# A change to a kernel

A Trainium2 kernel in raw Bass. Each change is traced through the code before it is run; then its result is given, and at the end why.

## The inputs

The reference program's inputs, by name, type and shape:

~~~text
x: float32 [100000, 128]
src: int32 [25000]
dst: int32 [25000]
edge_attr_50: float32 [25000, 50]
edge_weight: float32 [25000]
L0_gnn_W_n2m: float32 [128, 64]
L0_gnn_W_edge: float32 [50, 64]
L0_gnn_W_q: float32 [64, 64]
L0_gnn_b_q: float32 [64]
L0_gnn_W_k: float32 [64, 64]
L0_gnn_b_k: float32 [64]
L0_gnn_W_v: float32 [64, 64]
L0_gnn_b_v: float32 [64]
L0_gnn_W_e: float32 [64, 64]
L0_gnn_W_skip: float32 [64, 64]
L0_gnn_b_skip: float32 [64]
L0_gnn_W_beta: float32 [192, 1]
L0_gnn_W_m2n: float32 [64, 128]
L1_gnn_w1: float32 [128, 128]
L1_gnn_w2: float32 [128, 128]
L1_gnn_b: float32 [128]
~~~

## The kernel

This version passes the check below. Parts that the changes do not touch are left out, as marked.

~~~python
from contextlib import ExitStack
import concourse.bass as bass
from concourse import mybir
F32 = mybir.dt.float32
BF16 = mybir.dt.bfloat16
I32 = mybir.dt.int32
ALU = mybir.AluOpType
ACT = mybir.ActivationFunctionType
AX_X = mybir.AxisListType.X
P = 128
D = 128
DM = 64
R = 50
H = 4
C = DM // H
NJ = 4
GN = NJ * P
U = 4
EPS = 1e-5
TOP = 88.0
FAR = 1e38
NZ = 3
NP = 1
QSCALE = 1.0 / C ** 0.5
def wait(eng, sem, value):
    if not (isinstance(value, int) and value <= 0):
        eng.wait_ge(sem, value)
def live(k, lag, n):
    return not isinstance(k, int) or 0 <= k - lag < n
def back(k, u, it, lag):
    return k - lag, (u - lag) % U, it + (u - lag) // U
def uses(n, slot):
    return -(-(n - slot) // U)
def run_steps(eng, n, lag, step):
    first, whole = max(1, -(-lag // U)), (n - 1) // U
    for k in range(first * U):
        step(k, k % U, k // U)
    with eng.Fori(first, whole) as it:
        for u in range(U):
            step(it * U + u, u, it)
    for k in range(whole * U, n + lag):
        step(k, k % U, k // U)
def gnn_kernel(nc, x, xT, src, dst, ea, eaT, ew, w_n2mT, w_edgeT, w_q, b_q, w_k, b_k, w_v, b_v,
               w_e, w_skip, b_skip, w_beta, w_m2n, w_1, w_2, b_1, out):
    N = x.shape[0]
    E = src.shape[1]
    T = -(-E // (P * U)) * U
    EP = P * T
    G = -(-N // (GN * U)) * U
    assert G == T and G * GN - N < GN and EP - E < T
    VLAST = T - (EP - E)
    T2 = T // 2
    T4 = T // NJ
    G1 = T2 // 2
    GC = G1 + 8
    UV = 12
    h_tab = nc.dram_tensor("h_tab", (N, D), F32, kind="Internal").ap()
    h_two = nc.dram_tensor("h_two", (GC * GN, D), F32, kind="Internal").ap()
    hd_scr = nc.dram_tensor("hd_scr", (T2, P, 2 * D), F32, kind="Internal").ap()
    dst_tab = nc.dram_tensor("dst_s", (EP + 2, 1), I32, kind="Internal").ap()
    ea_s = nc.dram_tensor("ea_s", (EP, R), F32, kind="Internal").ap()
    ea_t = ea_s.rearrange("(p t) r -> p t r", p=P)
    eaT_s = nc.dram_tensor("eaT_s", (T2, R, 2 * P), F32, kind="Internal").ap()
    src_tab = nc.dram_tensor("src_s", (E, 1), I32, kind="Internal").ap()
    ew_tab = nc.dram_tensor("ew_s", (E, 1), F32, kind="Internal").ap()
    dst_s, src_s, ew_s = (tab.rearrange("n a -> a n") for tab in (dst_tab, src_tab, ew_tab))
    with ExitStack() as ctx:
        def sb(name, shape, dt=F32):
            return ctx.enter_context(nc.sbuf_tensor(name, shape, dt))
        def sem(name):
            return ctx.enter_context(nc.semaphore(name))
        pt = ctx.enter_context(nc.psum_tensor("pt", [P, 2, 512], F32))
        pk = ctx.enter_context(nc.psum_tensor("pk", [P, 2, 512], F32))
        pd = ctx.enter_context(nc.psum_tensor("pd", [P, 2, NJ, 256], F32))
# ... lines 75 to 78 left out
        agg = xdT_all
# ... lines 80 to 82 left out
        def scan_part(first, n):
            return scan_buf[:, H * first:H * (first + n)].rearrange("p (h t) -> p h t", h=H)
# ... lines 85 to 93 left out
        ew_t = sb("ew_t", [P, T])
        gidx = sb("gidx", [P, T, 2], I32)
        sidx = sb("sidx", [P, T], I32)
        ring_a = sb("ring_a", [P, U, D])
        ring_b = sb("ring_b", [P, U, D])
        pair = sb("pair", [P, 2, 2 * D])
        carg = pair[:, 0, 0:D]
        ea_in = sb("ea_in", [P, 1, R])
        q_sb = sb("q_sb", [P, 2, DM])
        prod = sb("prod", [P, 2, DM])
        o3 = sb("o3", [P, 2, 2 * DM])
        xg = sb("xg", [P, U, GN])
        hd_own = sb("hd_own", [P, 2 * D])
        hd2 = [ring_a[:, 0:2, :].rearrange("p a f -> p (a f)"), ring_a[:, 2:4, :].rearrange("p a f -> p (a f)"),
               ring_b[:, 2:4, :].rearrange("p a f -> p (a f)"), hd_own[:, :]]
        stats_b = sb("stats_b", [P, U, 2, 3])
        lv_b = sb("lv_b", [P, U, 2])
        rs_b = sb("rs_b", [P, U, 2])
        nb_b = sb("nb_b", [P, U, 2])
        xgT = scan_buf[:, 0:U * GN].rearrange("p (u n) -> p u n", u=U)
        hpre = sb("hpre", [P, U, GN])
        hpre_b = scan_buf[:, 2 * GN:4 * GN].rearrange("p (u n) -> p u n", u=U)
        hout_own = sb("hout", [P, 2, GN])
        hout = [hout_own[:, 0, :], hout_own[:, 1, :],
                scan_buf[:, U * GN:(U + 1) * GN], scan_buf[:, (U + 1) * GN:(U + 2) * GN]]
        idx2 = sb("idx2", [P, U, 2], I32)
# ... lines 120 to 126 left out
        def rs_of(ju, i):
            return rs[:, ju, i // 2, i % 2:i % 2 + 1]
        def nb_of(ju, i):
            return nb[:, ju, i // 2, i % 2:i % 2 + 1]
        def mean_of(ju, i):
            return stats[:, ju, i // 2, i % 2, 1:2]
        ident = sb("ident", [P, P])
# ... lines 134 to 137 left out
        r_o = sb("r_o", [P, 2, 2 * D + 1])
        r_c = sb("r_c", [DM, D + 1])
        ones3 = sb("ones3", [P, P], BF16)
# ... lines 141 to 144 left out
        bias_z4 = bias3[:, 2 * D + 1:3 * D + 1].rearrange("p (a n) -> p a n", a=1).to_broadcast([P, NJ, D])
# ... lines 146 to 166 left out
        CH = EP // 8
# ... lines 168 to 183 left out
        S = {n: sem(n) for n in (
            "w_in", "fill_e", "pad_in", "ea_cp", "z_cp", "edge_in", "edge_in2", "padded", "id0", "id1", "fills", "gp_fill", "wprod", "wcopy",
            "rows", "r_o", "rows_in", "dsteps", "issued", "drops", "drop_in", "checked", "ordered",
            "g_all", "g_iota", "g_rank", "ranked", "g_one", "g_ea", "g_out", "g_back", "g_turn",
            "t_a", "xsT_a", "kv_a", "q_a", "v_a", "pr_a", "al_a",
            "mm_d1", "cl_d1", "em_d1", "ep_d1", "be_d1", "pre_d1", "bn_d1", "lv_d1", "rs_d1", "nb_d1", "na_d1",
            "sc", "sc_pe", "sc_act",
            "os_b1", "t_b1", "oT_b1", "mm_b1", "cl_b1", "em_b1", "xb_b1", "ep_b1", "be_b1", "pre_b1", "bn_b1",
            "lv_b1", "rs_b1", "h_b1", "na_b1",
            "h_cp", "agg_b2", "run_b2", "t_d2", "hT_d2", "mm_d2", "u_d2", "bn_d2", "lv_d2", "rs_d2", "out_d2", "na_d2",
            "ag_c", "t_c", "tc_c", "mm_c", "u_c", "bn_c", "lv_c", "rs_c", "z_c")}
        ring = {n: [sem(f"{n}{u}") for u in range(U)] for n in (
            "xs_in", "xd_in", "ea_in", "xg_in", "xgT_in", "h_st",
            "hd_st", "h_sc", "hs_in", "hg_in", "z_st", "hd_in", "z_sc")}
        last = T // U * 16
        n0 = N - GN
        def node0(g):
            return n0 if isinstance(g, int) and g == G - 1 else g * GN
        def rows_of(tab, g):
            b = node0(g)
            if isinstance(b, int):
                return tab[b:b + GN, :].rearrange("(p j) f -> p (j f)", j=NJ)
            return tab[bass.ds(b, GN), :].rearrange("(p j) f -> p (j f)", j=NJ)
        def store_group(eng, tab, st, j, ju):
            if isinstance(j, int) and j == G - 1:
                for q in range(U):
                    eng.wait_ge(ring[st][q], last - (16 if q == ju else 0))
            eng.dma_start(rows_of(tab, j), hout[ju]).then_inc(ring[st][ju], 16)
        val_row = val[:, :, :, :].rearrange("p h c t -> p (h c t)")
        hv_in = [sem(f"hv_in{i}") for i in range(UV)]
        def h_rows(g):
            if g < G1:
                return xg[:, g % U, :]
            i = (g - G1) % UV
            return val_row[:, i * GN:(i + 1) * GN]
        def h_sem(g):
            return ring["hg_in"][g % U] if g < G1 else hv_in[(g - G1) % UV]
        def h_uses(g):
            return 16 * (g // U + 1) if g < G1 else 16 * ((g - G1) // UV + 1)
        def bank_of(g):
            return (g - G1 + 1) % 2 if g >= G1 else 0
        block = ctx.enter_context(nc.Block())
        @block.sync
        def _(sp):
# ... lines 228 to 239 left out
            sp.dma_start(ew_t[0:P - 1, :], ew[0:1, 0:(P - 1) * T].rearrange("a (p t) -> (a p) t", t=T))\
                .then_inc(S["edge_in"], 16)
            sp.dma_start(ew_t[P - 1:P, 0:VLAST], ew[0:1, (P - 1) * T:E]).then_inc(S["edge_in"], 16)
            sp.wait_ge(S["drops"], 1)
            sp.dma_start(drop_row, drop_p).then_inc(S["drop_in"], 16)
            sp.wait_ge(S["rows"], 1)
            for i in range(3):
                sp.dma_start(bias3[i:i + 1, :], brow_b[0:1, i, :]).then_inc(S["rows_in"], 16)
            sp.wait_ge(S["r_o"], 1)
            sp.dma_start(r_o[DM:P, 1, :], r_o[0:DM, 0, :]).then_inc(S["rows_in"], 16)
            sp.wait_ge(S["ea_cp"], 16)
            sp.wait_ge(S["ordered"], 1)
            def step_a(k, u, it):
                if live(k, 0, T):
                    if u % 2 == 0:
                        wait(sp, S["kv_a"], k - 2)
                        sp.dma_start(pair[0:R, u // 2, :], eaT_s[k // 2, :, :] if isinstance(k, int)
                                     else eaT_s[bass.ds(it * 2 + u // 2, 1), :, :].rearrange("a r n -> (a r) n"))\
                            .then_inc(ring["ea_in"][u // 2], 16)
                    wait(sp, S["pre_d1"], k - U + 1)
                    sp.dma_start(xg[:, u, :], rows_of(x, k)).then_inc(ring["xg_in"][u], 16)
                    wait(sp, S["mm_d1"], k - U + 1)
                    sp.dma_start(xgT[:, u, :], xT[k, :, :] if isinstance(k, int)
                                 else xT[bass.ds(k, 1), :, :].rearrange("a p n -> (a p) n"))\
                        .then_inc(ring["xgT_in"][u], 16)
                if live(k, 2 * U, T):
                    j, ju, _ = back(k, u, it, 2 * U)
                    wait(sp, S["na_d1"], j + 1)
                    store_group(sp, h_tab, "h_st", j, ju)
            run_steps(sp, T, 2 * U, step_a)
            for q in range(U):
                sp.wait_ge(ring["h_st"][q], last)
            def load_h(g):
                if U <= g < G1:
                    sp.wait_ge(S["u_d2"], g - U + 1)
                elif g >= G1 + UV:
                    sp.wait_ge(S["u_d2"], g - UV + 1)
                if g == G1:
                    sp.wait_ge(S["os_b1"], T2)
                if g == GC:
                    for q in range(U):
                        sp.wait_ge(ring["h_sc"][q], 32 * uses(T2, q))
                sp.dma_start(h_rows(g), rows_of(h_two if g < GC else h_tab, g)).then_inc(h_sem(g), 16)
            for g in range(GC):
                sp.dma_start(rows_of(h_two, g), rows_of(h_tab, g)).then_inc(S["h_cp"], 16)
            sp.wait_ge(S["h_cp"], 16 * GC)
            sp.wait_ge(S["mm_d1"], G)
# ... lines 287 to 289 left out
            for s in range(T2 + 5):
                j, g = s - 5, s // 2 + 2
                if j >= 0:
                    sp.wait_ge(S["h_b1"], j + 1)
                    sp.wait_ge(S["na_b1"], j + 1)
                    sp.dma_start(hd_scr[j, :, :], hd2[j % U]).then_inc(ring["hd_st"][j % U], 16)
                if s % 2 == 1 and U <= g < G1:
                    load_h(g)
            for g in range(G1, G):
                load_h(g)
            for q in range(U):
                sp.wait_ge(ring["hd_st"][q], 16 * uses(T2, q))
            for q in range(T4):
                u = q % U
                if q >= U:
                    sp.wait_ge(S["u_c"], q - U + 1)
                sp.dma_start(xg[:, u, :].rearrange("p (a n) -> p a n", a=2),
                             hd_scr[2 * q:2 * q + 2, :, :].rearrange("a p n -> p a n"))\
                    .then_inc(ring["hd_in"][u], 16)
            for q in range(U):
                sp.wait_ge(ring["z_st"][q], last)
                sp.wait_ge(ring["z_sc"][q], NJ * 16 * uses(T4, q))
        @block.gpsimd
        def _(gp):
            gp.memset(ident[:, :], 0.0).then_inc(S["id0"], 1)
            gp.wait_ge(S["id0"], 1)
            gp.affine_select(out=ident[:, :], in_=ident[:, :], compare_op=ALU.not_equal, fill=1.0, base=0,
# ... lines 317 to 319 left out
            with gp.If(unsorted > 0):
                gp.wait_ge(S["z_cp"], 16)
                gp.wait_ge(S["ea_cp"], 16)
                gp.dma_start(dst_all.bitcast(I32), dst_s[0:1, 1:EP + 1].to_broadcast([P, EP])).then_inc(S["g_all"], 16)
                gp.iota(jrow.bitcast(I32), [[1, CH]], base=0, channel_multiplier=0).then_inc(S["g_iota"], 1)
                gp.iota(eidx.bitcast(I32), [[1, T]], base=0, channel_multiplier=T).then_inc(S["g_iota"], 1)
                gp.memset(ea_in[:, 0, :], 0.0).then_inc(S["g_one"], 1)
                gp.wait_ge(S["g_one"], 1)
                gp.wait_ge(S["ranked"], 1)
# ... lines 329 to 358 left out
                gp.dma_start(ew_t[0:P - 1, :], ew_s[0:1, 0:(P - 1) * T].rearrange("a (p t) -> (a p) t", t=T))\
                    .then_inc(S["g_back"], 16)
                gp.dma_start(ew_t[P - 1:P, 0:VLAST], ew_s[0:1, (P - 1) * T:E]).then_inc(S["g_back"], 16)
                for i, shift in enumerate((1, 0, 2)):
                    gp.dma_start(d_int[i], dst_s[0:1, shift:shift + EP].rearrange("a (p t) -> (a p) t", t=T))\
                        .then_inc(S["g_back"], 16)
                with gp.Fori(0, T2) as q:
                    for i in range(2):
# ... lines 367 to 369 left out
                        gp.dma_start(eaT_s[bass.ds(q, 1), :, i * P:(i + 1) * P].rearrange("a r p -> p (a r)"),
                                     ea_in[:, 0, :], allow_slow_non_contiguous=True).then_inc(S["g_turn"], 16)
                        gp.wait_ge(S["g_turn"], q * 64 + (32 * i + 32))
                gp.wait_ge(S["g_back"], 7 * 16)
# ... lines 374 to 376 left out
            for k in range(T):
# ... lines 378 to 380 left out
                gp.indirect_dma_start(out=ring_a[:, u, :], out_offset=None, in_=x[:, :],
                                      in_offset=bass.IndirectOffsetOnAxis(ap=gidx[:, k, 0:1], axis=0))\
                    .then_inc(ring["xs_in"][u], 16)
                gp.indirect_dma_start(out=ring_b[:, u, :], out_offset=None, in_=x[:, :],
                                      in_offset=bass.IndirectOffsetOnAxis(ap=gidx[:, k, 1:2], axis=0))\
                    .then_inc(ring["xd_in"][u], 16)
            for q in range(U):
                gp.wait_ge(ring["h_st"][q], last)
            gp.wait_ge(S["h_cp"], 16 * GC)
            for k in range(T2):
                u = k % U
                gp.wait_ge(S["h_b1"], k + 1)
                gp.wait_ge(S["na_b1"], k + 1)
                for i in range(2):
                    gp.indirect_dma_start(out=h_tab[:, :],
                                          out_offset=bass.IndirectOffsetOnAxis(ap=sidx[:, 2 * k + i:2 * k + i + 1], axis=0),
                                          in_=hd2[u][:, i * D:(i + 1) * D], in_offset=None, bounds_check=top_row,
                                          oob_is_err=False).then_inc(ring["h_sc"][u], 16)
            for q in range(U):
                gp.wait_ge(ring["h_sc"][q], 32 * uses(T2, q))
            gp.wait_ge(S["t_a"], T)
            gp.wait_ge(S["mm_b1"], T2)
            for q in range(U):
                gp.wait_ge(ring["hd_st"][q], 16 * uses(T2, q))
            for k in range(T + 3):
                if k < T:
                    u = k % U
                    if k >= U:
                        gp.wait_ge(S["agg_b2"], k - U + 1)
                    gp.indirect_dma_start(out=ring_a[:, u, :], out_offset=None, in_=h_tab[:, :],
                                          in_offset=bass.IndirectOffsetOnAxis(ap=gidx[:, k, 0:1], axis=0))\
                        .then_inc(ring["hs_in"][u], 16)
                j = k - 3
                if j >= 0:
                    gp.wait_ge(ring["hs_in"][j % U], 16 * (j // U + 1))
                    gp.tensor_tensor(agg[:, j, :], ring_a[:, j % U, :], ew_t[:, j:j + 1].to_broadcast([P, D]),
                                     ALU.mult).then_inc(S["agg_b2"], 1)
            for q in range(U):
                gp.wait_ge(ring["z_st"][q], last)
                gp.wait_ge(ring["hs_in"][q], last)
            for k in range(T):
                q, i = k // NJ, k % NJ
                if i == 0:
                    gp.wait_ge(S["z_c"], q + 1)
                gp.indirect_dma_start(out=out[:, :],
                                      out_offset=bass.IndirectOffsetOnAxis(ap=sidx[:, k:k + 1], axis=0),
                                      in_=hout[q % U][:, i * D:(i + 1) * D], in_offset=None, bounds_check=top_row,
                                      oob_is_err=False).then_inc(ring["z_sc"][q % U], 16)
        @block.tensor
        def _(pe):
            pe.wait_ge(S["w_in"], 16 * 16)
            pe.matmul(pk[:, 0, 0:3 * DM], n2mT, kvq_w, start=True, stop=True).then_inc(S["wprod"], 1)
            pe.matmul(pk[0:R, 1, 0:DM], edgeT, e_w, start=True, stop=True).then_inc(S["wprod"], 1)
            pe.matmul(pt[0:DM, 0, 0:P], skip_w, n2mT, start=True, stop=True).then_inc(S["wprod"], 1)
            pe.wait_ge(S["wcopy"], 2)
            pe.matmul(pt[:, 1, 0:D + 1], wnsT, r_c[:, :], start=True, stop=True).then_inc(S["wprod"], 1)
            pe.matmul(pd[0:1, 0, 0, 0:D + 1], bskip, r_c[:, :], start=True, stop=True).then_inc(S["wprod"], 1)
            pe.wait_ge(S["wcopy"], 5)
            pe.wait_ge(S["rows_in"], 4 * 16)
            pe.wait_ge(S["id1"], 1)
            for k in range(T + 1):
                if k > 0:
                    j = k - 1
                    pe.wait_ge(S["xsT_a"], j + 1)
                    pe.wait_ge(ring["ea_in"][j // 2 % 2], 16 * (j // 4 + 1))
                    if j > 1:
                        pe.wait_ge(S["v_a"], j - 1)
# ... lines 448 to 453 left out
                if k < T:
                    u = k % U
                    pe.wait_ge(ring["xs_in"][u], 16 * (k // U + 1))
                    pe.wait_ge(ring["xd_in"][u], 16 * (k // U + 1))
                    if k > 1:
                        pe.wait_ge(S["xsT_a"], k - 1)
                    pe.transpose(pt[:, u % 2, 0:P], ring_b[:, u, :], ident[:, :])
                    pe.transpose(pt[:, u % 2, P:2 * P], ring_a[:, u, :], ident[:, :]).then_inc(S["t_a"], 1)
                    pe.wait_ge(ring["xgT_in"][u], 16 * (k // U + 1))
                    if k > 1:
                        pe.wait_ge(S["pre_d1"], k - 1)
                    for b in range(2):
                        pe.matmul(pd[:, u % 2, 2 * b:2 * b + 2, 0:D + 1], ones3[:, :], bias_x2,
                                  start=True, stop=False)
                        for j in (2 * b, 2 * b + 1):
                            mm = pe.matmul(pd[:, u % 2, j, 0:D + 1], xgT[:, u, j * P:(j + 1) * P], w_sx[:, 0:D + 1],
                                           start=False, stop=j % 2 == 1)
                    mm.then_inc(S["mm_d1"], 1)
            pe.wait_ge(S["sc"], 1)
            pe.transpose(pt[0:H, 0, 0:P], sum_a[:, 0:H], ident[:, :])
            pe.transpose(pt[0:H, 0, P:2 * P], sum_b[:, 0:H], ident[:, :]).then_inc(S["sc_pe"], 1)
            pe.wait_ge(S["sc"], 2)
            pe.transpose(pt[:, 1, 0:H], cumT[0:H, 0:P], ident[0:H, 0:H]).then_inc(S["sc_pe"], 1)
            pe.wait_ge(S["sc"], 4)
            pe.transpose(pt[0:DM + H, 0, 0:P], sum_a[:, 0:DM + H], ident[:, :])
            pe.transpose(pt[0:DM + H, 0, P:2 * P], sum_b[:, 0:DM + H], ident[:, :]).then_inc(S["sc_pe"], 1)
            pe.wait_ge(S["sc"], 5)
            pe.transpose(pt[:, 1, 0:DM + H], cumT[0:DM + H, 0:P], ident[0:DM + H, 0:DM + H]).then_inc(S["sc_pe"], 1)
            pe.wait_ge(S["sc"], 6)
            def b1_turn(k):
                pe.wait_ge(S["os_b1"], k + 1)
                if k > 0:
                    pe.wait_ge(S["oT_b1"], k)
                pe.transpose(pt[:, 1, 0:P], o3[:, k % 2, :], ident[:, :]).then_inc(S["t_b1"], 1)
            def b1_product(j):
                pe.wait_ge(S["oT_b1"], j + 1)
                if j > 1:
                    pe.wait_ge(S["pre_b1"], j - 1)
                for i in range(2):
                    o = pd_bank[:, j % 2, i, 0:2 * D + 1]
                    pe.matmul(o, ones3[:, :], bias3[:, 0:2 * D + 1], start=True, stop=False)
                    pe.matmul(o, xdT_all[:, 2 * j + i, :], w_sx[:, :], start=False, stop=False)
                    mm = pe.matmul(o, ring_b[:, j % 2, :], r_o[:, i, :], start=False, stop=True)
                mm.then_inc(S["mm_b1"], 1)
            def d2_turn(g):
                pe.wait_ge(h_sem(g), h_uses(g))
                if g == G1:
                    pe.wait_ge(S["oT_b1"], T2)
                elif 0 < g <= G1 + 1:
                    pe.wait_ge(S["hT_d2"], g if g < G1 else g - 1)
                elif g > 0:
                    pe.wait_ge(S["hT_d2"], g - 1)
                for i in range(NJ):
                    mm = pe.transpose(pt[:, bank_of(g), i * P:(i + 1) * P], h_rows(g)[:, i * D:(i + 1) * D], ident[:, :])
                mm.then_inc(S["t_d2"], 1)
            def d2_product(g):
                pe.wait_ge(S["hT_d2"], g + 1)
                if g > 1:
                    pe.wait_ge(S["u_d2"], g - 1)
                pe.matmul(pk[:, g % 2, :].rearrange("p (j f) -> p j f", j=NJ), ones3[:, :], bias_z4,
                          start=True, stop=False)
                for i in range(NJ):
                    mm = pe.matmul(pk[:, g % 2, i * D:(i + 1) * D], xgT[:, g % 2, i * P:(i + 1) * P],
                                   w1_sb[:, :], start=False, stop=i == NJ - 1)
                mm.then_inc(S["mm_d2"], 1)
            b1_turn(0)
            for s in range(T2):
                if s + 1 < T2:
                    b1_turn(s + 1)
                b1_product(s)
                if s % 2 == 0:
                    d2_turn(s // 2)
                    if s > 0:
                        d2_product(s // 2 - 1)
            for g in range(G1, G + 1):
                if g < G:
                    d2_turn(g)
                d2_product(g - 1)
            pe.wait_ge(S["u_d2"], G)
            pe.wait_ge(S["sc"], 7)
            pe.transpose(pt[:, 0, 0:P], sum_a, ident[:, :])
            pe.transpose(pt[:, 0, P:2 * P], sum_b, ident[:, :]).then_inc(S["sc_pe"], 1)
            pe.wait_ge(S["sc"], 8)
            pe.transpose(pt[:, 1, 0:D], cumT[:, 0:P], ident[:, :]).then_inc(S["sc_pe"], 1)
            for k in range(T4 + 1):
                if k < T4:
                    u = k % 2
                    pe.wait_ge(ring["hd_in"][k % U], 16 * (k // U + 1))
                    if k > 1:
                        pe.wait_ge(S["tc_c"], k - 1)
                    for i in range(NJ):
                        pe.transpose(pd_bank[:, u, 0, i * P:(i + 1) * P], xg[:, k % U, i * D:(i + 1) * D], ident[:, :])
                    pe.wait_ge(S["ag_c"], k + 1)
                    for i in range(NJ):
                        mm = pe.transpose(pd_bank[:, u, 1, i * P:(i + 1) * P], agg[:, NJ * k + i, :], ident[:, :])
                    mm.then_inc(S["t_c"], 1)
                if k > 0:
                    j = k - 1
                    pe.wait_ge(S["tc_c"], j + 1)
                    if j > 1:
                        pe.wait_ge(S["u_c"], j - 1)
                    pe.matmul(pk[:, j % 2, :].rearrange("p (j f) -> p j f", j=NJ), ones3[:, :], bias_z4,
                              start=True, stop=False)
                    for i in range(NJ):
                        o = pk[:, j % 2, i * D:(i + 1) * D]
                        pe.matmul(o, xgT[:, j % 2, i * P:(i + 1) * P], w1_sb[:, :], start=False, stop=False)
                        mm = pe.matmul(o, xgT[:, 2 + j % 2, i * P:(i + 1) * P], w2_sb[:, :], start=False,
                                       stop=i == NJ - 1)
                    mm.then_inc(S["mm_c"], 1)
        def inv_std(act, spread, per, log_v, r, mv_sem, lv_sem, rs_sem, j):
            wait(act, mv_sem, j + 1)
            act.activation(log_v, spread, ACT.Ln, bias=eps_c[:, 0:1], scale=per).then_inc(lv_sem, 1)
            wait(act, lv_sem, j + 1)
            act.activation(r, log_v, ACT.Exp, scale=-0.5).then_inc(rs_sem, 1)
        def exp_minus(act, e, logit, cl_sem, em_sem, j):
            act.activation(e, logit, ACT.Relu, bias=top_c[:, 0:1]).then_inc(cl_sem, 1)
            wait(act, cl_sem, j + 1)
            act.activation(e, e, ACT.Exp, bias=top_c[:, 0:1], scale=-1.0).then_inc(em_sem, 1)
        eps_c = sb("eps_c", [P, 1])
        top_c = sb("top_c", [P, 1])
        @block.scalar
        def _(act):
# ... lines 576 to 594 left out
            act.wait_ge(S["wprod"], 3)
            act.activation(wnsT, pt[0:DM, 0, 0:P], ACT.Copy).then_inc(S["wcopy"], 1)
            act.wait_ge(S["wprod"], 4)
            act.activation(w_sx[:, 0:D + 1], pt[:, 1, 0:D + 1], ACT.Copy).then_inc(S["wcopy"], 1)
            act.wait_ge(S["id1"], 1)
            act.activation(w_sx[:, D + 1:2 * D + 1], ident[:, :], ACT.Copy).then_inc(S["wcopy"], 1)
            def scale_rows(ju, n, first=0):
                for i in range(first, n):
                    ins = act.activation(hout[ju][:, i * D:(i + 1) * D], hpre[:, ju, i * D:(i + 1) * D],
                                         ACT.Identity, bias=nb_of(ju, i), scale=rs_of(ju, i))
                return ins
            act.wait_ge(S["z_cp"], 16)
            def step_a(k, u, it):
                if live(k, 1, T):
                    j, ju, _ = back(k, u, it, 1)
                    wait(act, S["kv_a"], j + 1)
                    wait(act, S["pr_a"], j - 1)
                    kv = pk[:, ju % 2, DM:2 * DM].rearrange("p (h c) -> p h c", h=H)
                    vo = val[:, :, :, j] if isinstance(j, int) else \
                        val[:, :, :, bass.ds(j, 1)].rearrange("p h c a -> p h (c a)")
                    act.activation(vo, kv, ACT.Copy).then_inc(S["v_a"], 1)
                    act.activation(q_sb[:, ju % 2, :], pk[:, ju % 2, 2 * DM:3 * DM], ACT.Copy).then_inc(S["q_a"], 1)
                if live(k, 0, T):
                    wait(act, S["t_a"], k + 1)
                    wait(act, S["kv_a"], k)
                    act.activation((xT_two[:, k:k + 2, :] if isinstance(k, int) else xT_two[:, bass.ds(k, 2), :])
                                   .rearrange("p a n -> p (a n)"), pt[:, u % 2, 0:2 * P], ACT.Copy)\
                        .then_inc(S["xsT_a"], 1)
                    wait(act, S["mm_d1"], k + 1)
                    wait(act, S["pre_d1"], k - 1)
                    exp_minus(act, em[:, u % 2, :], pd[:, u % 2, :, D], S["cl_d1"], S["em_d1"], k)
                if live(k, 3, T):
                    g, gu, itg = back(k, u, it, 3)
                    wait(act, S["nb_d1"], g + 1)
                    wait(act, ring["h_st"][gu], 16 * itg)
                    scale_rows(gu, NJ - 1)
                if live(k, 1, T):
                    wait(act, S["bn_d1"], j + 1)
                    act.activation(lv[:, ju, :, :], stats[:, ju, :, :, 2], ACT.Ln, bias=eps_c[:, 0:1], scale=1.0 / D)\
                        .then_inc(S["lv_d1"], 1)
                if live(k, 3, T):
                    scale_rows(gu, NJ, NJ - 1).then_inc(S["na_d1"], 1)
                if live(k, 1, T):
                    wait(act, S["lv_d1"], j + 1)
                    act.activation(rs[:, ju, :, :], lv[:, ju, :, :], ACT.Exp, scale=-0.5).then_inc(S["rs_d1"], 1)
            run_steps(act, T, 3, step_a)
            act.wait_ge(S["sc"], 3)
            act.activation(decay[:, :, :], decay[:, :, :], ACT.Exp).then_inc(S["sc_act"], 1)
            act.activation(alpha[:, :, :], alpha[:, :, :], ACT.Exp).then_inc(S["sc_act"], 1)
            def b1_evict(k):
                act.wait_ge(S["t_b1"], k + 1)
                if k > 1:
                    act.wait_ge(S["mm_b1"], k - 1)
                act.activation(ring_b[:, k % 2, :], pt[:, 1, 0:P], ACT.Copy).then_inc(S["oT_b1"], 1)
            def b1_gate(j):
                act.wait_ge(S["mm_b1"], j + 1)
                if j > 1:
                    act.wait_ge(S["pre_b1"], j - 1)
                exp_minus(act, em[:, j % 2, 0:2], pd_bank[:, j % 2, :, D], S["cl_b1"], S["em_b1"], j)
                act.activation(pair[:, j % 2, :].rearrange("p (i f) -> p i f", i=2),
                               pd_bank[:, j % 2, :, D + 1:2 * D + 1], ACT.Copy).then_inc(S["xb_b1"], 1)
            def b1_rows(j):
                ju = j % U
                act.wait_ge(S["h_b1"], j + 1)
                if j >= U:
                    act.wait_ge(ring["h_sc"][ju], 32 * (j // U))
                    act.wait_ge(ring["hd_st"][ju], 16 * (j // U))
                for i in range(NP):
                    ins = act.activation(hd2[ju][:, i * D:(i + 1) * D], hpre_b[:, ju, i * D:(i + 1) * D],
                                         ACT.Identity, bias=nb_b[:, ju, i:i + 1], scale=rs_b[:, ju, i:i + 1])
                ins.then_inc(S["na_b1"], 1)
            def d2_evict(g):
                act.wait_ge(S["t_d2"], g + 1)
                if g > 1:
                    act.wait_ge(S["mm_d2"], g - 1)
                act.activation(xgT[:, g % 2, :], pt[:, bank_of(g), :], ACT.Copy).then_inc(S["hT_d2"], 1)
            def d2_rows(g):
                act.wait_ge(S["out_d2"], g + 1)
                if g >= U:
                    act.wait_ge(ring["z_st"][g % U], 16 * (g // U))
                scale_rows(g % U, NZ).then_inc(S["na_d2"], 1)
            def d2_store(g):
                act.wait_ge(S["na_d2"], g + 1)
                store_group(act, out, "z_st", g, g % U)
            def d2_spread(g):
                inv_std(act, stats[:, g % U, :, :, 2], 1.0 / D, lv[:, g % U, :, :], rs[:, g % U, :, :],
                        S["bn_d2"], S["lv_d2"], S["rs_d2"], g)
            act.wait_ge(S["sc"], 6)
            b1_evict(0)
            for s in range(T2 + 3):
                if s + 1 < T2:
                    b1_evict(s + 1)
                if s < T2:
                    b1_gate(s)
                if 0 <= s - 3:
                    b1_rows(s - 3)
                if 0 <= s - 1 < T2:
                    j = s - 1
                    inv_std(act, stats_b[:, j % U, :, 2], 1.0 / D, lv_b[:, j % U, :], rs_b[:, j % U, :],
                            S["bn_b1"], S["lv_b1"], S["rs_b1"], j)
                g = s // 2
                if s < T2 and s % 2 == 0:
                    d2_evict(g)
                    if g >= 4:
                        d2_rows(g - 4)
                    if g >= 5:
                        d2_store(g - 5)
# ... lines 702 to 711 left out
            for k in range(T4 + 3):
# ... lines 713 to 716 left out
                if k < T4:
# ... lines 718 to 721 left out
                    act.activation(xgT[:, u, :], pd_bank[:, u, 0, :], ACT.Copy)
                    act.activation(xgT[:, 2 + u, :], pd_bank[:, u, 1, :], ACT.Copy).then_inc(S["tc_c"], 1)
        @block.vector
        def _(dve):
            chain = [0]
            s_ch = sem("chain")
            def link(ins):
                chain[0] += 1
                ins.then_inc(s_ch, 1)
                dve.wait_ge(s_ch, chain[0])
# ... lines 732 to 736 left out
            dve.memset(s_int, 0)
            dve.memset(ew_t[:, :], 0.0).then_inc(S["fill_e"], 1)
            dve.memset(bias3[:, :], 0.0)
            dve.memset(eps_c[:, :], EPS)
# ... lines 741 to 751 left out
            dve.tensor_scalar(r_o[0:DM, 0, 0:D], m2n_w, -1.0, None, ALU.mult)
            dve.tensor_tensor(r_o[0:DM, 0, D:D + 1], beta_w[:, 0:1], beta_w[:, 2:3], ALU.add).then_inc(S["r_o"], 1)
            dve.tensor_tensor(r_c[:, D:D + 1], beta_w[:, 1:2], beta_w[:, 2:3], ALU.subtract).then_inc(S["wcopy"], 1)
            dve.wait_ge(S["drop_in"], 16)
# ... lines 756 to 812 left out
            def pair_stats(ju, pairs):
                for i in range(pairs):
                    two = hpre[:, ju, 2 * i * D:2 * (i + 1) * D].rearrange("p (j f) -> p f j", j=2)
                    ins = dve.bn_stats(stats[:, ju, i, :, :].rearrange("p j s -> p (j s)"), two)
                return ins
            def neg_mean(ju, pairs):
                return dve.scalar_tensor_tensor(out=nb[:, ju, 0:pairs, :], in0=stats[:, ju, 0:pairs, :, 1],
                                                scalar=-1.0, in1=rs[:, ju, 0:pairs, :], op0=ALU.mult, op1=ALU.mult)
            def normalise(to, pieces, ju, n, first=0):
                for i in range(first, n):
                    ins = dve.tensor_scalar(to(i), pieces(i), mean_of(ju, i), rs_of(ju, i),
                                            ALU.subtract, ALU.mult)
                return ins
# ... lines 826 to 927 left out
            def b1_gather_o(k):
                if k > 1:
                    dve.wait_ge(S["t_b1"], k - 1)
                dve.tensor_tensor(o3[:, k % 2, :].rearrange("p (i h c) -> p h c i", i=2, h=H),
                                  val[:, :, :, 2 * k:2 * k + 2],
                                  alpha[:, :, 2 * k:2 * k + 2].rearrange("p h (a i) -> p h a i", a=1)
                                  .to_broadcast([P, H, C, 2]), ALU.mult).then_inc(S["os_b1"], 1)
            def b1_mix(j):
                ju = j % U
                dve.wait_ge(S["em_b1"], j + 1)
                dve.tensor_scalar(ep[:, j % 2, 0:2], em[:, j % 2, 0:2], 1.0, None, ALU.add).then_inc(S["ep_b1"], 1)
                dve.wait_ge(S["ep_b1"], j + 1)
                dve.reciprocal(beta[:, j % 2, 0:2], ep[:, j % 2, 0:2]).then_inc(S["be_b1"], 1)
                dve.wait_ge(S["xb_b1"], j + 1)
                if j >= U:
                    dve.wait_ge(S["h_b1"], j - U + 1)
                    dve.wait_ge(S["na_b1"], j - U + 1)
                dve.wait_ge(S["be_b1"], j + 1)
                for i in range(2):
                    ins = dve.scalar_tensor_tensor(out=hpre_b[:, ju, i * D:(i + 1) * D], in0=pd_bank[:, j % 2, i, 0:D],
                                                   scalar=beta[:, j % 2, i:i + 1],
                                                   in1=pair[:, j % 2, i * D:(i + 1) * D], op0=ALU.mult, op1=ALU.add)
                ins.then_inc(S["pre_b1"], 1)
                dve.wait_ge(S["pre_b1"], j + 1)
                dve.bn_stats(stats_b[:, ju, :, :].rearrange("p j s -> p (j s)"),
                             hpre_b[:, ju, :].rearrange("p (j f) -> p f j", j=2)).then_inc(S["bn_b1"], 1)
            def b1_rows(j):
                ju = j % U
                dve.wait_ge(S["rs_b1"], j + 1)
                dve.scalar_tensor_tensor(out=nb_b[:, ju, :], in0=stats_b[:, ju, :, 1], scalar=-1.0, in1=rs_b[:, ju, :],
                                         op0=ALU.mult, op1=ALU.mult)
                if j >= U:
                    dve.wait_ge(ring["h_sc"][ju], 32 * (j // U))
                    dve.wait_ge(ring["hd_st"][ju], 16 * (j // U))
                for i in range(NP, 2):
                    ins = dve.tensor_scalar(hd2[ju][:, i * D:(i + 1) * D], hpre_b[:, ju, i * D:(i + 1) * D],
                                            stats_b[:, ju, i, 1:2], rs_b[:, ju, i:i + 1], ALU.subtract, ALU.mult)
                ins.then_inc(S["h_b1"], 1)
            def run_sum(t):
                dve.wait_ge(S["agg_b2"], t + 1)
                if t > 1:
                    dve.wait_ge(S["run_b2"], t - 1)
                if t > 0:
                    dve.scalar_tensor_tensor(out=agg[:, t, :], in0=agg[:, t - 1, :], scalar=same[:, t:t + 1],
                                             in1=agg[:, t, :], op0=ALU.mult, op1=ALU.add).then_inc(S["run_b2"], 1)
            def d2_relu(j):
                ju = j % U
                if j >= U:
                    dve.wait_ge(S["out_d2"], j - U + 1)
                    dve.wait_ge(S["na_d2"], j - U + 1)
                dve.wait_ge(S["mm_d2"], j + 1)
                dve.wait_ge(h_sem(j), h_uses(j))
                dve.scalar_tensor_tensor(out=hpre[:, ju, :], in0=pk[:, j % 2, :], scalar=0.0, in1=h_rows(j),
                                         op0=ALU.max, op1=ALU.add).then_inc(S["u_d2"], 1)
            def d2_rows(g):
                gu = g % U
                dve.wait_ge(S["rs_d2"], g + 1)
                neg_mean(gu, NJ // 2)
                if g >= U:
                    dve.wait_ge(ring["z_st"][gu], 16 * (g // U))
                normalise(lambda i: hout[gu][:, i * D:(i + 1) * D],
                          lambda i: hpre[:, gu, i * D:(i + 1) * D], gu, NJ, NZ).then_inc(S["out_d2"], 1)
            def d2_stats(j):
                dve.wait_ge(S["u_d2"], j + 1)
                pair_stats(j % U, NJ // 2).then_inc(S["bn_d2"], 1)
            b1_gather_o(0)
            b1_gather_o(1)
            for s in range(T2 + 2):
                if s + 2 < T2:
                    b1_gather_o(s + 2)
                if 0 <= s - 1 < T2:
                    b1_mix(s - 1)
                if 0 <= s - 2:
                    b1_rows(s - 2)
                g = s // 2
                if s < T2 and s % 2 == 0 and g >= 2:
                    d2_stats(g - 2)
                elif s < T2 and s % 2 == 1:
                    if g >= 1:
                        d2_relu(g - 1)
                    if g >= 3:
                        d2_rows(g - 3)
# ... lines 1010 to 1026 left out
            dve.tensor_copy(sum_a, agg[:, T - 1, :])
            dve.tensor_copy(sum_b, psame[:, T - 1:T].to_broadcast([P, D])).then_inc(S["sc"], 1)
            dve.wait_ge(S["sc_pe"], 5)
            dve.memset(cumT[:, 0:1], 0.0)
# ... lines 1031 to 1035 left out
            for k in range(T4 + 3):
# ... lines 1037 to 1043 left out
                if 0 <= j < T4:
                    dve.wait_ge(S["mm_c"], j + 1)
                    dve.wait_ge(ring["hd_in"][j % U], 16 * (j // U + 1))
                    if j >= U:
                        dve.wait_ge(S["z_c"], j - U + 1)
                    dve.scalar_tensor_tensor(out=hpre[:, j % U, :], in0=pk[:, j % 2, :], scalar=0.0,
                                             in1=xg[:, j % U, :], op0=ALU.max, op1=ALU.add).then_inc(S["u_c"], 1)
                if g >= 0:
                    dve.wait_ge(S["rs_c"], g + 1)
                    if g < U:
                        dve.wait_ge(ring["z_st"][g], last)
                    else:
                        dve.wait_ge(ring["z_sc"][g % U], NJ * 16 * (g // U))
                    normalise(lambda i: hout[g % U][:, i * D:(i + 1) * D],
                              lambda i: hpre[:, g % U, i * D:(i + 1) * D], g % U, NJ).then_inc(S["z_c"], 1)
# ... lines 1059 to 1061 left out
_OUT = ((100000, 128), "float32")
def kernel(**inputs):
# ... lines 1064 to 1089 left out
    args = {k: nc.dram_tensor(f"in_{k}", v.shape, _mybir.dt.from_np(v.dtype), kind="ExternalInput").ap()
            for k, v in arrays.items()}
    out = nc.dram_tensor("out_z", _OUT[0], _mybir.dt.from_np(_np.dtype(_OUT[1])), kind="ExternalOutput").ap()
# ... lines 1093 to 1096 left out
~~~

## The check

Each version is built for the chip and then run in the instruction-level simulator with its race detector on. The run must end, and the outputs must be finite and agree with the reference within bounds. A version can fail by a data race, a semaphore race, a deadlock, NaN or inf, wrong values, a read of memory that it has not written, or a refusal by the build. The simulator fills memory that was never written with NaN and refuses most reads of bytes that still belong to an earlier tile.

## Change 1, to the kernel above

~~~diff
--- before.py
+++ after.py
@@ -54,6 +54,7 @@
     G1 = T2 // 2
     GC = G1 + 8
     UV = 12
+    WARM = 9
     h_tab = nc.dram_tensor("h_tab", (N, D), F32, kind="Internal").ap()
     h_two = nc.dram_tensor("h_two", (GC * GN, D), F32, kind="Internal").ap()
     hd_scr = nc.dram_tensor("hd_scr", (T2, P, 2 * D), F32, kind="Internal").ap()
@@ -104,6 +105,8 @@
         o3 = sb("o3", [P, 2, 2 * DM])
         xg = sb("xg", [P, U, GN])
         hd_own = sb("hd_own", [P, 2 * D])
+        oT_own = sb("oT_own", [P, P])
+        oT = [ring_b[:, 0, :], ring_b[:, 1, :], oT_own[:, :]]
         hd2 = [ring_a[:, 0:2, :].rearrange("p a f -> p (a f)"), ring_a[:, 2:4, :].rearrange("p a f -> p (a f)"),
                ring_b[:, 2:4, :].rearrange("p a f -> p (a f)"), hd_own[:, :]]
         stats_b = sb("stats_b", [P, U, 2, 3])
@@ -193,9 +196,13 @@
             "h_cp", "agg_b2", "run_b2", "t_d2", "hT_d2", "mm_d2", "u_d2", "bn_d2", "lv_d2", "rs_d2", "out_d2", "na_d2",
             "ag_c", "t_c", "tc_c", "mm_c", "u_c", "bn_c", "lv_c", "rs_c", "z_c")}
         ring = {n: [sem(f"{n}{u}") for u in range(U)] for n in (
-            "xs_in", "xd_in", "ea_in", "xg_in", "xgT_in", "h_st",
-            "hd_st", "h_sc", "hs_in", "hg_in", "z_st", "hd_in", "z_sc")}
+            "xs_in", "xd_in", "xg_in", "xgT_in", "h_st",
+            "hd_st", "h_sc", "hg_in", "z_st", "hd_in", "z_sc")}
         last = T // U * 16
+        ring["ea_in"] = [sem(f"ea_in{i}") for i in range(2)]
+        UG = U + 2
+        GL = U
+        hs_in = [sem(f"hs_in{i}") for i in range(UG)]
         n0 = N - GN
         def node0(g):
             return n0 if isinstance(g, int) and g == G - 1 else g * GN
@@ -262,11 +269,7 @@
                     sp.dma_start(xgT[:, u, :], xT[k, :, :] if isinstance(k, int)
                                  else xT[bass.ds(k, 1), :, :].rearrange("a p n -> (a p) n"))\
                         .then_inc(ring["xgT_in"][u], 16)
-                if live(k, 2 * U, T):
-                    j, ju, _ = back(k, u, it, 2 * U)
-                    wait(sp, S["na_d1"], j + 1)
-                    store_group(sp, h_tab, "h_st", j, ju)
-            run_steps(sp, T, 2 * U, step_a)
+            run_steps(sp, T, 0, step_a)
             for q in range(U):
                 sp.wait_ge(ring["h_st"][q], last)
             def load_h(g):
@@ -402,22 +405,20 @@
             gp.wait_ge(S["mm_b1"], T2)
             for q in range(U):
                 gp.wait_ge(ring["hd_st"][q], 16 * uses(T2, q))
-            for k in range(T + 3):
+            for k in range(T + GL):
                 if k < T:
-                    u = k % U
-                    if k >= U:
-                        gp.wait_ge(S["agg_b2"], k - U + 1)
-                    gp.indirect_dma_start(out=ring_a[:, u, :], out_offset=None, in_=h_tab[:, :],
+                    if k >= UG:
+                        gp.wait_ge(S["agg_b2"], k - UG + 1)
+                    gp.indirect_dma_start(out=agg[:, k, :], out_offset=None, in_=h_tab[:, :],
                                           in_offset=bass.IndirectOffsetOnAxis(ap=gidx[:, k, 0:1], axis=0))\
-                        .then_inc(ring["hs_in"][u], 16)
-                j = k - 3
+                        .then_inc(hs_in[k % UG], 16)
+                j = k - GL
                 if j >= 0:
-                    gp.wait_ge(ring["hs_in"][j % U], 16 * (j // U + 1))
-                    gp.tensor_tensor(agg[:, j, :], ring_a[:, j % U, :], ew_t[:, j:j + 1].to_broadcast([P, D]),
+                    gp.wait_ge(hs_in[j % UG], 16 * (j // UG + 1))
+                    gp.tensor_tensor(agg[:, j, :], agg[:, j, :], ew_t[:, j:j + 1].to_broadcast([P, D]),
                                      ALU.mult).then_inc(S["agg_b2"], 1)
             for q in range(U):
                 gp.wait_ge(ring["z_st"][q], last)
-                gp.wait_ge(ring["hs_in"][q], last)
             for k in range(T):
                 q, i = k // NJ, k % NJ
                 if i == 0:
@@ -493,7 +494,7 @@
                     o = pd_bank[:, j % 2, i, 0:2 * D + 1]
                     pe.matmul(o, ones3[:, :], bias3[:, 0:2 * D + 1], start=True, stop=False)
                     pe.matmul(o, xdT_all[:, 2 * j + i, :], w_sx[:, :], start=False, stop=False)
-                    mm = pe.matmul(o, ring_b[:, j % 2, :], r_o[:, i, :], start=False, stop=True)
+                    mm = pe.matmul(o, oT[j % 3], r_o[:, i, :], start=False, stop=True)
                 mm.then_inc(S["mm_b1"], 1)
             def d2_turn(g):
                 pe.wait_ge(h_sem(g), h_uses(g))
@@ -517,10 +518,11 @@
                                    w1_sb[:, :], start=False, stop=i == NJ - 1)
                 mm.then_inc(S["mm_d2"], 1)
             b1_turn(0)
+            b1_turn(1)
             for s in range(T2):
-                if s + 1 < T2:
-                    b1_turn(s + 1)
                 b1_product(s)
+                if s + 2 < T2:
+                    b1_turn(s + 2)
                 if s % 2 == 0:
                     d2_turn(s // 2)
                     if s > 0:
@@ -543,6 +545,9 @@
                         pe.wait_ge(S["tc_c"], k - 1)
                     for i in range(NJ):
                         pe.transpose(pd_bank[:, u, 0, i * P:(i + 1) * P], xg[:, k % U, i * D:(i + 1) * D], ident[:, :])
+                    for _ in range(WARM):
+                        pe.matmul(pt[:, 0, :].rearrange("p (j f) -> p j f", j=NJ), ones3[:, :], bias_z4,
+                                  start=True, stop=True)
                     pe.wait_ge(S["ag_c"], k + 1)
                     for i in range(NJ):
                         mm = pe.transpose(pd_bank[:, u, 1, i * P:(i + 1) * P], agg[:, NJ * k + i, :], ident[:, :])
@@ -637,15 +642,19 @@
                 if live(k, 1, T):
                     wait(act, S["lv_d1"], j + 1)
                     act.activation(rs[:, ju, :, :], lv[:, ju, :, :], ACT.Exp, scale=-0.5).then_inc(S["rs_d1"], 1)
-            run_steps(act, T, 3, step_a)
+                if live(k, 4, T):
+                    g, gu, _ = back(k, u, it, 4)
+                    wait(act, S["na_d1"], g + 1)
+                    store_group(act, h_tab, "h_st", g, gu)
+            run_steps(act, T, 4, step_a)
             act.wait_ge(S["sc"], 3)
             act.activation(decay[:, :, :], decay[:, :, :], ACT.Exp).then_inc(S["sc_act"], 1)
             act.activation(alpha[:, :, :], alpha[:, :, :], ACT.Exp).then_inc(S["sc_act"], 1)
             def b1_evict(k):
                 act.wait_ge(S["t_b1"], k + 1)
-                if k > 1:
-                    act.wait_ge(S["mm_b1"], k - 1)
-                act.activation(ring_b[:, k % 2, :], pt[:, 1, 0:P], ACT.Copy).then_inc(S["oT_b1"], 1)
+                if k > 2:
+                    act.wait_ge(S["mm_b1"], k - 2)
+                act.activation(oT[k % 3], pt[:, 1, 0:P], ACT.Copy).then_inc(S["oT_b1"], 1)
             def b1_gate(j):
                 act.wait_ge(S["mm_b1"], j + 1)
                 if j > 1:
@@ -681,11 +690,12 @@
                         S["bn_d2"], S["lv_d2"], S["rs_d2"], g)
             act.wait_ge(S["sc"], 6)
             b1_evict(0)
+            b1_evict(1)
             for s in range(T2 + 3):
-                if s + 1 < T2:
-                    b1_evict(s + 1)
                 if s < T2:
                     b1_gate(s)
+                if s + 2 < T2:
+                    b1_evict(s + 2)
                 if 0 <= s - 3:
                     b1_rows(s - 3)
                 if 0 <= s - 1 < T2:
@@ -990,11 +1000,11 @@
             def d2_stats(j):
                 dve.wait_ge(S["u_d2"], j + 1)
                 pair_stats(j % U, NJ // 2).then_inc(S["bn_d2"], 1)
-            b1_gather_o(0)
-            b1_gather_o(1)
+            for s in range(3):
+                b1_gather_o(s)
             for s in range(T2 + 2):
-                if s + 2 < T2:
-                    b1_gather_o(s + 2)
+                if s + 3 < T2:
+                    b1_gather_o(s + 3)
                 if 0 <= s - 1 < T2:
                     b1_mix(s - 1)
                 if 0 <= s - 2:
~~~

### Trace

1. Hunks in order.
- Constant `WARM = 9`.
- New SBUF tensor `oT_own` [128,128] fp32 and list `oT` = `ring_b` slots 0 and 1, then `oT_own`.
- Semaphores: `ea_in` goes from 4 to 2, `hs_in` from 4 to `UG = 6` outside `ring`; `GL = 4`.
- Sync loses the `h_tab` stores; its lag becomes 0.
- The b2 gathers write `agg[:, k, :]` instead of `ring_a`, the multiply is in place, and the closing `hs_in` waits go.
- `b1_product` reads `oT[j % 3]`; turns run two ahead.
- Nine matmuls into `pt[:, 0, :]` per phase-c trip.
- ACT gains the `h_tab` stores at lag 4; its evict uses three slots, after the gate.
- DVE runs `b1_gather_o` three ahead.

2. Sizes. N = 100000 and GN = 512 give G = T = 196, T2 = 98, T4 = 49, G1 = 49. Semaphore count: -2 for `ea_in`, +2 for `hs_in`, net zero. `oT_own` adds 512 bytes per partition; several allocations are left out, so the SBUF total cannot be formed.

3. `ea_in`. Sync uses `ring["ea_in"][u // 2]`, indices 0 and 1; PE uses `[j // 2 % 2]`, also 0 and 1. PE's value `16 * (j // 4 + 1)` matches one load per four steps on each semaphore. Printed lines use no index 2 or 3.

4. Sync with lag 0. `first = max(1, 0) = 1` and `whole = 48`, so k runs 0..3, the Fori covers 4..191, and the tail is 192..195. Were the removed `na_d1` waits protecting a load? Each load has its own guard: `kv_a` at k-2 for `pair`, `pre_d1` at k-3 for `xg`, `mm_d1` at k-3 for `xgT`. No load writes `hout`. The later `ring["h_st"][q], last` waits remain, and ACT now supplies those increments.

5. Stores on ACT. Lag 4: prologue k = 0..3 stores nothing, the Fori stores 0..187, and the tail k = 192..199 stores 188..195. `back(k, u, it, 4)` gives slot `u`. Inside the step `g, gu` are reassigned only after both lag-3 uses, so `scale_rows(gu, NJ, NJ - 1)` still sees the lag-3 slot. ACT and DMA are asynchronous; is the data complete? `wait(act, S["na_d1"], g + 1)` waits on the increment of the last scaling of group g, attached to the ACTIVATE itself; ACT runs FIFO per the Trainium skill's PSUM page.

6. Slot reuse on ACT. Group 4 scales `hout[0]` at k = 7 after `h_st[0] >= 16`; the store of group 0 was issued at k = 4. Generally store g-4 is issued at step g and needed at step g+3, so ACT never waits for a DMA it has yet to issue. Group 195 (k = 199) is an int with ju = 3: `h_st[0..2] >= 784` and `h_st[3] >= 768`. Groups 192..194 were issued at k = 196..198, and group 191 at k = 195. These waits can be met and they order the overlapping rows. Each `h_st` semaphore has one DMA in flight, because rewriting the slot awaited the previous one in full.

7. Does d2 overwrite `hout` under an outstanding `h_tab` store? ACT's `d2_rows` waits `out_d2`, which descends from loads that sync issues after all `h_st` reach 784. Ordered.

8. Gathers into `agg` = `xdT_all`. Readers of the old contents are `b1_product` matmuls; Pool waits `S["mm_b1"], T2` first. The table is complete: `h_sc` waits of `32 * uses` precede the gathers.
- k = 0..5: no wait; semaphores 0..5. At k = 4, j = 0 waits `hs_in[0] >= 16` and multiplies, giving `agg_b2` = 1; k = 5 gives 2.
- k = 6: wait `agg_b2 >= 1`, satisfied by the same queue; semaphore 0 is reused after its value 16 was consumed.
- k = 100: wait >= 95, and the count after step 99 is 96.
- k = 196..199: j = 192..195. For j = 195, `195 % 6 = 3`, value 16*33; slot 3 receives k = 3, 9, ..., 195, which is 33 gathers.

Every gather is awaited in the loop, so the removed tail waits cost nothing.

9. The in-place multiply has identical element order in source and destination, and both operands are SBUF, legal for Pool. DVE's `run_sum(t)` waits `agg_b2 >= t + 1`, and touches rows t-1 and t only. Gather k never shares a row with it, since row k is multiplied only after its own gather.

10. Three-slot `oT`. Evict 0, 1, 2 write slots 0, 1, 2 without a `mm_b1` wait. Evict 3 waits `mm_b1 >= 1`: product 0, which read slot 0, is finished. Evict 97 waits 95: product 94, slot 1, and 97 % 3 = 1. The product waits `oT_b1 >= j + 1`. `hd2[2]` is `ring_b[:, 2:4]`, disjoint from slots 0 and 1. All of `oT_own` is written by evict 2 before product 2.

11. PSUM bank 1 of `pt`. Turn k waits `oT_b1 >= k`, so it follows the read by evict k-1; evict k waits `t_b1 >= k + 1`. `d2_turn` below G1 uses bank 0, and G1 waits `oT_b1 >= T2`. No bank meeting is left unordered.

12. Can the new order deadlock? Opening: DVE gathers 0 and 1, and gather 2 waits `t_b1 >= 1`. PE turn 0, then turn 1 after evict 0, then product 0. ACT evict 0, evict 1, gate 0 after product 0, evict 2 after turn 2, which follows product 0 and gather 2. Middle, DVE step s: gather s+3 waits `t_b1 >= s + 2`, i.e. turn s+1, issued at PE step s-1 after product s-1. That product wants `pre_b1 >= s - 2`, while DVE has completed mix s-2, count s-1. Turn s+1 wants evict s, at ACT step s-2, behind gate s-2, product s-2 and the remainder of ACT step s-3. The last includes `d2_rows`, which needs DVE step s-4. Every edge goes to an earlier DVE step. End: turn 97 at s = 95, evict 97 at s = 95, gather 97 at s = 94; products and gates continue to 97.

13. `o3`: gather k waits `t_b1 >= k - 1`, so turn k-2 is complete before its slot is overwritten. The load of group G1 over `val` still waits `os_b1 >= T2`.

14. Warm matmuls. Shape 128 x 4 x 128 = 512 fp32, one bank, with the same operands as the `pk` bias matmul. Does somebody still read `pt[:, 0]`? PE has passed `sc >= 8`, after which only bank 1 is transposed. The DVE lines that read bank 0 before the eighth increment are left out; the printed order (`sc_pe` 5, then bank 1 gated on `sc` 8) fits the read ending there. Later phase-c transposes use `pd_bank`, products use `pk`; warm results are never read.

15. Weighing: no ordering fault is found. The riskiest new access is the gather straight into `agg`, closed by `gp.wait_ge(S["mm_b1"], T2)` and the per-slot `hs_in` wait. Remaining doubts are the unseen bank-0 reader and the SBUF total. The forecast is a pass.

Verdict before the run: it passes the check (chance of passing: 88 in 100).

### Result

The version passed the check. It also gave the right result on a Trainium2 chip.

## Why change 1 passed

A near version failed with a data race:

~~~text
PsumBankConflict: PSUM bank conflict (core 0): Activation READ(pt) and the earlier PE WRITE(pt) both use PSUM bank 1, partitions 0-31, and nothing orders them: the earlier instruction is PE instruction #2169 and engine Activation is only synchronized with PE instructions through #2168.
Prior Instruction I-8394 :  PE Matmult wait:S[os_b1]>=2 out=[dt.float32@pt_set+640:[[1024, 128], [1, 128]]] in=[dt.float32@ident_set:[[128, 128], [1, 128]], dt.float32@o3_set+128:[[256, 128], [1, 128]]] start_tensor_calc=True stop_tensor_calc=True is_transpose=True tile_size=(128, 128) tile_position=(0, 0)  update:S[t_b1]++1
[cut]
~~~

From that version to this one:

~~~diff
--- before.py
+++ after.py
@@ -484,7 +484,7 @@
             def b1_turn(k):
                 pe.wait_ge(S["os_b1"], k + 1)
-                if k > 1:
-                    pe.wait_ge(S["oT_b1"], k - 1)
-                pe.transpose(pt[:, 1, k % 2 * P:(k % 2 + 1) * P], o3[:, k % 2, :], ident[:, :]).then_inc(S["t_b1"], 1)
+                if k > 0:
+                    pe.wait_ge(S["oT_b1"], k)
+                pe.transpose(pt[:, 1, 0:P], o3[:, k % 2, :], ident[:, :]).then_inc(S["t_b1"], 1)
             def b1_product(j):
                 pe.wait_ge(S["oT_b1"], j + 1)
@@ -521,7 +521,7 @@
             b1_turn(1)
             for s in range(T2):
+                b1_product(s)
                 if s + 2 < T2:
                     b1_turn(s + 2)
-                b1_product(s)
                 if s % 2 == 0:
                     d2_turn(s // 2)
@@ -655,5 +655,5 @@
                 if k > 2:
                     act.wait_ge(S["mm_b1"], k - 2)
-                act.activation(oT[k % 3], pt[:, 1, k % 2 * P:(k % 2 + 1) * P], ACT.Copy).then_inc(S["oT_b1"], 1)
+                act.activation(oT[k % 3], pt[:, 1, 0:P], ACT.Copy).then_inc(S["oT_b1"], 1)
             def b1_gate(j):
                 act.wait_ge(S["mm_b1"], j + 1)
~~~

The easiest place to break was bank 1 of `pt`, which PE's turns write and ACT's evicts read while turns now run two ahead. In this version `b1_turn(k)` does `pe.wait_ge(S["oT_b1"], k)` for every k > 0, so turn k starts only after evict k-1 has read the bank, and evict k waits `t_b1 >= k + 1`. One bank, strictly alternating.

The near version put odd and even turns in separate 128-column ranges of the bank and waited only `oT_b1 >= k - 1`, and only for k > 1. Turn 1 then had no `oT_b1` wait at all. The message shows it: a transpose that waited `S[os_b1]>=2`, with output at `pt_set+640` (512 + 128: bank 1, columns 128 to 255), against an ACT read of bank 1, partitions 0-31. The reader's own line is cut from the message, but ACT is synchronized only through PE instruction #2168, the one before turn 1, so it is evict 0, which reads columns 0 to 127; evict 1 would have waited for turn 1. Different columns do not help: the PSUM page says a different address in the same bank and quadrant still collides, and the checker's message counts by bank too.

Moving `b1_product(s)` before `b1_turn(s + 2)` goes with the stricter wait but is not what orders the bank: turn s+2 now needs evict s+1, and product s, which needs no evict later than s, no longer queues behind that wait.

The trace in hindsight. The forecast was right. Step 11 decided it: turn k waits `oT_b1 >= k`, evict k waits `t_b1 >= k + 1`. Step 12 holds when recounted: "turn 97 at s = 95, evict 97 at s = 95, gather 97 at s = 94" is right for 98 trips, and so is "Turn s+1 wants evict s, at ACT step s-2, behind gate s-2, product s-2". Step 14's claim about readers of bank 0 before `sc` 8 rested on left-out lines, and step 2 formed no SBUF total; the pass settles both for this build, and the chip run gave the right result.

To carry over. When a PE-to-ACT handoff through PSUM is run further ahead, check that each write waits for the previous read of the same bank and quadrant; splitting the bank by columns does not separate the two engines.
